# A change to a kernel

A Trainium2 kernel in raw Bass. Each change is traced through the code before it is run; then its result is given, and at the end why.

## The inputs

From the reference program:

~~~python
kernel_name = 'mk_gps_d1_gnn_r8_a39a78'
~~~

The reference program's inputs, by name, type and shape:

~~~text
x: float32 [6250, 256]
src: int32 [100000]
dst: int32 [100000]
L0_gnn_W: float32 [256, 256]
L0_gnn_conv_bias: float32 [256]
L0_gnn_ln_weight: float32 [256]
L0_gnn_ln_bias: float32 [256]
L0_gnn_prelu_a: float32 [1]
L0_mix_t: float32 [4]
L0_mix_w_qkv: float32 [256, 384]
L0_mix_mem_kv: float32 [2, 4, 32, 4]
L0_mix_w_out: float32 [128, 256]
L0_mix_b_out: float32 [256]
L0_mix_g_out: float32 [256]
L0_mix_g_pre: float32 [256]
L0_ffn_gamma: float32 [256]
L0_ffn_beta: float32 [256]
L0_ffn_Wr: float32 [256, 8]
L0_ffn_br: float32 [8]
L0_ffn_W1: float32 [8, 256, 512]
L0_ffn_b1: float32 [8, 512]
L0_ffn_W2: float32 [8, 512, 256]
L0_ffn_b2: float32 [8, 256]
~~~

## The kernel

This version passes the check below. Parts that the changes do not touch are left out, as marked.

~~~python
import concourse.bass as bass
from concourse import mybir
from contextlib import ExitStack
f32, i32, bf16, f16 = mybir.dt.float32, mybir.dt.int32, mybir.dt.bfloat16, mybir.dt.float16
i16 = mybir.dt.int16
ALU, ACT, AX = mybir.AluOpType, mybir.ActivationFunctionType, mybir.AxisListType
P = 128
N, E, D = 6250, 100000, 256
NX, HID, EPS = 8, 512, 1e-5
HEADS, DH, MEM = 4, 32, 4
KC = D // P
HC = HID // P
T = -(-N // P)
TAIL = N - (T - 1) * P
NP = T * P
GC = 4
GE = GC * P
NG = -(-E // GE)
GH = NG // 2
WIN = 96
# ... lines 21 to 26 stand in the diff
DW = 8
DLIM = P - DW
MD = ND * GC
GQ = NG - ND
FIRST = (1 - GQ) % 4
ZR = 6
WC = 2
NWC = -(-T // WC)
ACCW = N + P
assert ACCW >= (N // WIN + 1) * WIN and ND < GH and NG == 2 * GH and NG == 4 * T and NC % (2 * OHC) == 0 and T % 4 == 1
# ... lines 37 to 40 left out
assert (NTILE - 1) % 4 == 0
IB = 7
NB = 7
assert 2 * T == 2 * NB * IB
ZS = 16
UN = 4
U = T // UN
W1ROW = KC * HID + HC
def build(nc, a_x, a_src, a_dst, a_gw, a_cb, a_lnw, a_lnb, a_pre, a_wqkv, a_mk, a_mv, a_wout, a_bout,
          a_gout, a_gpre, a_gamma, a_beta, a_wr, a_br, a_w1, a_w2, a_b2, a_out):
# ... lines 51 to 53 left out
    with ExitStack() as ctx:
        def sb(name, shape, dt=f32):
            return ctx.enter_context(nc.sbuf_tensor(name, shape, dt))
        def semaphore(phase, name):
            phase.append(nc.alloc_semaphore(name))
            return phase[-1]
# ... lines 60 to 63 left out
        R2 = sb("R2", [P, KC * NP])
        R3 = sb("R3", [P, KC * ACCW])
        RG = sb("RG", [P, 4 * W1ROW])
        x_all = R1[:, 0:T * D].rearrange("p (t f) -> p t f", f=D)
        zT = R2[:, :].rearrange("p (k n) -> p k n", k=KC)
        y_all = x_all
        o_all = x_all
        adj = [R1[:, b * T * P:(b + 1) * T * P].rearrange("p (j n) -> p j n", n=P) for b in range(2)]
        def o_tile(t):
            return zT[:, :, bass.ds(t * P, P)]
# ... lines 74 to 76 left out
        grows = RG[:, 0:16 * D].rearrange("p (s f) -> p s f", f=D)
        dstrel = sb("dstrel", [P, NG + 1, GC])
        dslow = R1[:, 0:NC].rearrange("p (g c) -> p g c", c=GC)
        gw = RG[:, 4 * D:6 * D].rearrange("p (k n) -> p k n", k=KC)
        cbias, lnw, lnb = (RG[:, k * D:(k + 1) * D] for k in (6, 7, 8))
        stats = RG[:, 9 * D:9 * D + 6 * T].rearrange("p (t s) -> p t s", s=6)
        mv = RG[:, 9 * D + 6 * T:9 * D + 8 * T].rearrange("p (t s) -> p t s", s=2)
# ... lines 84 to 99 left out
        valid = sb("valid", [P, 1])
        negbig = sb("negbig", [P, 1])
        wqkv = sb("wqkv", [P, KC, 384])
        gpre = sb("gpre", [P, KC])
        gamma = sb("gamma", [P, KC])
        beta = sb("beta", [P, KC])
        wr = sb("wr", [P, KC, NX])
        wout = sb("wout", [P, D])
        cw = wout
        bout = sb("bout", [P, D])
        gout = sb("gout", [P, D])
        pre = sb("pre", [P, 1])
        brr = sb("brr", [P, NX])
        mk = sb("mk", [P, MEM])
        mvv = sb("mvv", [P, MEM])
        deg = sb("deg", [P, T])
        dinv = sb("dinv", [P, T])
        rstd = sb("rstd", [P, T])
        zs_s = sb("zs_s", [P, T])
        zs_b = sb("zs_b", [P, T])
        cq = sb("cq", [P, T])
        x1s = sb("x1s", [P, T])
        x1b = sb("x1b", [P, T])
        ssq = sb("ssq", [P, T])
        sa = sb("sa", [P, T])
        sc = sb("sc", [P, T])
        sd = sb("sd", [P, T])
        slot = sb("slot", [P, 4, D])
# ... lines 128 to 140 left out
            def done(self, ins):
                self.n = self.n + 1
                ins.then_inc(self.s, 1)
                self.eng.wait_ge(self.s, self.n)
# ... lines 145 to 149 left out
        tmpf = R3[:, 5120:6144].rearrange("p (h e) -> p h e", h=2)
        dT = R3[:, 6144:6144 + NC].rearrange("p (g c) -> p g c", c=GC)
        dTi = R3[:, 7000:7000 + NC].bitcast(i32)
        hiI = R3[:, 7800:7800 + NC].bitcast(i32)
        loI = R3[:, 8600:8600 + NC].bitcast(i32)
# ... lines 155 to 164 stand in the diff
        root3, val3, tmp3 = (RG[:, 3560 + 3 * T * k:3560 + 3 * T * (k + 1)] for k in range(3))
        negmean, total_x = sd[:, :], sa[:, :]
        iwin_i = slotb[:, 1, 0:P].bitcast(i32)
        cols = sb("cols", [P, 16])
# ... lines 169 to 173 left out
        TWICE = 2 * FULL - E
        assert 0 <= TWICE < GE
        phase = []
        with nc.Block() as block:
# ... lines 178 to 183 stand in the diff
            dv = semaphore(phase, "p_dve_order")
            pl = semaphore(phase, "p_pool_order")
            rel_ok = semaphore(phase, "p_rel_ready")
            tr_ok = semaphore(phase, "p_transposed")
# ... lines 188 to 191 left out
            oh_ok = semaphore(phase, "p_onehots_ready")
            oh_free = semaphore(phase, "p_onehots_free")
            deg_ok = semaphore(phase, "p_deg_ready")
            slow_ok = semaphore(phase, "p_outside_ready")
            slow_out = semaphore(phase, "p_outside_stored")
            root_in = semaphore(phase, "p_root_in")
            root_ok = semaphore(phase, "p_root_done")
            aff_ok = semaphore(phase, "p_affine_ready")
            z_ok = semaphore(phase, "p_z_ready")
            sum_ok = semaphore(phase, "p_sums")
# ... lines 202 to 205 left out
            def _(sp):
                for src_, dst_, sem_ in ((a_dst, dst_ld, d_in), (a_src, src_ld, e_in)):
                    for h, at in enumerate((0, E - FULL)):
                        sp.dma_start(dst_[0:GH, h, :], src_[at:at + FULL].rearrange("(p e) -> p e", e=GE)).then_inc(sem_, 16)
                sp.wait_ge(pads, 1)
                for k in range(7):
                    lo, hi = 7 * k, min(7 * k + 7, T - 1)
# ... lines 213 to 218 stand in the diff
                    sp.wait_ge(z_ok, q * 4 + 4)
                    sp.dma_start(table[bass.ds(q * (4 * P), 4 * P), :].rearrange("(t p) f -> p t f", p=P),
                                 zslot[:, 4 * h:4 * h + 4, :]).then_inc(tw[h], 16)
                with nc.sync.Fori(0, T // ZS) as i:
                    for h in range(4):
                        write(i * 4 + h, h)
                sp.wait_ge(z_ok, T)
                sp.dma_start(table[(T - 1) * P:N, :], zslot[0:TAIL, 0, :]).then_inc(tw[0], 16)
                for h in range(4):
# ... lines 228 to 269 stand in the diff
                    for u in range(UN):
# ... lines 271 to 277 stand in the diff
                        act.wait_ge(tw[h], turn * 16)
                        act.wait_ge(zt_ps, q * 4 - 12)
                    for u in range(4):
                        act.activation(zslot[:, 4 * h + u, :],
                                       x_all[:, bass.ds(q * 4 + u, 1), :].rearrange("p a f -> p (a f)"),
                                       ACT.Identity, bias=zs_b[:, bass.ds(q * 4 + u, 1)],
                                       scale=zs_s[:, bass.ds(q * 4 + u, 1)]).then_inc(z_ok, 1)
                for h in range(4):
                    z_tiles(h, h, 0)
                with nc.scalar.Fori(1, T // ZS) as i:
# ... lines 288 to 291 left out
                act.activation(zslot[:, 0, :], x_all[:, T - 1, :], ACT.Identity, bias=zs_b[:, T - 1:T],
                               scale=zs_s[:, T - 1:T]).then_inc(z_ok, 1)
            @block.gpsimd
            def _(pool):
                n = 0
                def step(ins):
                    nonlocal n
                    n += 1
                    ins.then_inc(pl, 1)
                    pool.wait_ge(pl, n)
                step(nc.gpsimd.memset(ident[:, :], 0.0))
                step(nc.gpsimd.affine_select(out=ident[:, :], in_=ident[:, :], compare_op=ALU.not_equal, fill=1.0,
                                             base=0, pattern=[[-1, P]], channel_multiplier=1))
                pool.sem_inc(const, 1)
                step(nc.gpsimd.iota(iox[:, :, :], pattern=[[1, P], [0, OHC]], base=0, channel_multiplier=0,
                                    allow_small_or_imprecise_dtypes=True))
                step(nc.gpsimd.iota(iwin_i, pattern=[[1, P]], base=0, channel_multiplier=0))
                step(nc.gpsimd.tensor_copy(iwin[:, :], iwin_i))
                pool.sem_inc(const, 1)
                step(nc.gpsimd.memset(ones[:, :], 1.0))
                step(nc.gpsimd.affine_select(out=tri[:, :], in_=ones[:, :], compare_op=ALU.is_gt, fill=0.0,
                                             base=0, pattern=[[1, P]], channel_multiplier=-1))
                step(nc.gpsimd.affine_select(out=valid[:, :], in_=ones[:, 0:1], compare_op=ALU.is_gt, fill=0.0,
                                             base=TAIL, pattern=[[0, 1]], channel_multiplier=-1))
                step(nc.gpsimd.memset(inblk, 0.0))
                for a, b in DBLK:
                    step(nc.gpsimd.tensor_copy(inblk[:, a:b], ident[:, a:a + 1].to_broadcast([P, b - a])))
                step(nc.gpsimd.affine_select(out=isd[:, 0:1], in_=ones[:, 0:1], compare_op=ALU.is_gt, fill=0.0,
                                             base=ND, pattern=[[0, 1]], channel_multiplier=-1))
                step(nc.gpsimd.affine_select(out=isd[:, 1:2], in_=ones[:, 0:1], compare_op=ALU.is_ge, fill=float(WIN // DW),
                                             base=-ND, pattern=[[0, 1]], channel_multiplier=1))
                pool.sem_inc(const, 1)
# ... lines 324 to 330 stand in the diff
                    pool.wait_ge(zt_ok, t + 5)
                    nc.gpsimd.tensor_copy(acc[:, :, bass.ds(t * P, P)], zT[:, :, bass.ds(t * P, P)]).then_inc(pl, 1)
                with nc.gpsimd.Fori(0, U) as i:
                    for u in range(0, UN, 2):
                        own_rows(i * UN + u)
                pool.wait_ge(zt_ok, T + 4)
                nc.gpsimd.tensor_copy(acc[:, :, (T - 1) * P:N], zT[:, :, (T - 1) * P:N]).then_inc(pl, 1)
# ... lines 338 to 344 stand in the diff
                    if n == 1:
                        pe.wait_ge(const, 3)
                        pe.wait_ge(least_ok, 1)
                        nc.tensor.matmul(ps[6][0:GH, 500:501], inblk[0:GH, 0:GH], least[0:GH, 0:1], start=True,
# ... lines 349 to 358 left out
                pe.wait_ge(tr_ev, 1)
                for k in range(GC + 1):
                    last = nc.tensor.transpose(ps[0][0:1, k * GH:(k + 1) * GH], cols[0:GH, 4 + k:5 + k],
                                               ident[0:GH, 0:GH])
# ... lines 363 to 371 stand in the diff
                        last.then_inc(oh_free, 1)
                nc.tensor.matmul(ps[7][:, 0:T], zeroB, zeroB[:, 0:T], start=False, stop=True).then_inc(deg_ok, 1)
                def flip(t, u):
                    pe.wait_ge(z_ok, t + 1)
# ... lines 376 to 380 left out
                with nc.tensor.Fori(0, T // ZS) as i:
# ... lines 382 to 385 left out
            def _(v):
                nc.vector.memset(x_all[:, T - 1, :], 0.0).then_inc(pads, 1)
                nc.vector.memset(dstrel[:, NG, :], -1.0)
                nc.vector.memset(zeroB, 0.0).then_inc(oh_ok, 1)
                ch = Chain(v, dv)
                v.wait_ge(d_in, 16 * 2)
                h = slice(0, GH)
# ... lines 393 to 404 left out
                ch.done(nc.vector.tensor_scalar(cut[h, :], cols[h, 4:8], float(DLIM), None, ALU.is_gt))
# ... lines 406 to 415 left out
                v.wait_ge(e_in, 16 * 2)
                ch.done(nc.vector.tensor_copy(srcf[h, :, :], src_ld[h, :, :]))
                v.sem_inc(rel_ok, 1)
                ch.done(nc.vector.tensor_scalar(tmpf[h, :, :], dstf[h, :, :], float(N), None, ALU.is_lt))
# ... lines 420 to 428 left out
                ch.done(nc.vector.tensor_copy(hiB, hiI))
                ch.done(nc.vector.tensor_copy(loB, loI))
                v.wait_ge(tr_ev, 4)
                nc.vector.tensor_scalar(slowT[:, 0:ND, :], dstrel[:, 0:ND, :], float(DW), -1e6, ALU.is_lt, ALU.mult)
                ch.done(nc.vector.tensor_scalar(slowT[:, ND:NG, :], dstrel[:, ND:NG, :], float(WIN), -1e6, ALU.is_lt,
# ... lines 434 to 437 left out
                ch.done(nc.vector.tensor_copy(base_i[0:1, :], ps[6][0:1, 0:NG]))
                ch.done(nc.vector.tensor_scalar(off_i[0:1, :, :].rearrange("p c g -> p (c g)"), ps[0][0:1, 0:GC * GH], 0.0,
                                                float(DLIM), ALU.max, ALU.min))
                ch.done(nc.vector.tensor_copy(first_i[0:1, :], ps[0][0:1, GC * GH:(GC + 1) * GH]))
# ... lines 442 to 493 stand in the diff
                    nc.vector.tensor_copy(zT[:, :, bass.ds(t * P, P)],
                                          ps[u][:, 0:D].rearrange("p (k n) -> p k n", k=KC)).then_inc(zt_ok, 1)
                with nc.vector.Fori(0, U) as i:
                    for u in range(UN):
                        if u % 2 == 1:
                            v.wait_ge(zt_ps, i * UN + (u + 1))
                            nc.vector.tensor_copy(acc[:, :, bass.ds((i * UN + u) * P, P)],
                                                  ps[u][:, 0:D].rearrange("p (k n) -> p k n", k=KC))
                        keep(i * UN + u, u)
                keep(T - 1, 0)
        over(phase)
        rs = cq
# ... lines 506 to 514 left out
        spare = slot[:, 2:4, :].rearrange("p s f -> p (s f)")
        hotk = [ohk[:, 0, :], ohk[:, 1, :], spare[:, 0:196].bitcast(bf16), spare[:, 196:392].bitcast(bf16)]
        hots = [ohs[:, 0, :], ohs[:, 1, :], ohs[:, 2, :], spare[:, 392:392 + P // 2].bitcast(bf16)]
        xring = [slot[:, 0, :], slot[:, 1, :], slotb[:, 0, :]]
# ... lines 519 to 531 left out
        def share(q, lo, hi, n):
            if not lo <= q < hi:
                return range(0)
            return range(n * (q - lo) // (hi - lo), n * (q - lo + 1) // (hi - lo))
# ... lines 536 to 538 left out
        def chunks(q):
            for (g0, g1), lo, hi in zip(DBLK, BUILT, BUILT[1:]):
                for m in share(q, lo, hi, (g1 - g0) * GC):
# ... lines 542 to 548 left out
        def block_of(m):
            return next(b for b, (g0, g1) in enumerate(DBLK) if m < g1 * GC)
        phase = []
        with nc.Block() as block:
# ... lines 553 to 587 left out
            sq_ok = semaphore(phase, "a_o_squared")
# ... lines 589 to 592 left out
            root_in = semaphore(phase, "a_root_in")
            root_ok = semaphore(phase, "a_root_done")
# ... lines 595 to 597 left out
            def _(sp):
# ... lines 599 to 618 left out
                sp.dma_start(cbias, a_cb.unsqueeze(0).to_broadcast([P, D])).then_inc(late, 16)
                sp.dma_start(lnw, a_lnw.unsqueeze(0).to_broadcast([P, D])).then_inc(late, 16)
                sp.wait_ge(pe_done, GQ - 1)
                sp.dma_start(lnb, a_lnb.unsqueeze(0).to_broadcast([P, D])).then_inc(late, 16)
                sp.wait_ge(late, 16 * 4)
            @block.gpsimd
            def _(pool):
                for q in range(GQ):
                    if q >= 4:
                        pool.wait_ge(pe_done, q - 3)
                    for c in range(GC):
                        s = 4 * ((q + FIRST) % 4) + c
                        nc.gpsimd.indirect_dma_start(
                            out=grows[:, s, :], out_offset=None, in_=table,
                            in_offset=bass.IndirectOffsetOnAxis(ap=srci[:, ND + q, c:c + 1], axis=0),
                        ).then_inc(got[s], 16)
            @block.tensor
            def _(pe):
# ... lines 637 to 670 left out
                def keys(t):
                    if t >= 2:
                        pe.wait_ge(k_max, t - 1)
                    for k in range(KC):
                        last = nc.tensor.matmul(psA[t % 2][:, 0:P], zT[:, k, t * P:(t + 1) * P], wqkv[:, k, P:2 * P],
                                                start=k == 0, stop=k == KC - 1)
                    last.then_inc(k_ps, 1)
                def keys_values(t):
# ... lines 679 to 681 left out
                    for k in range(KC):
                        last = nc.tensor.matmul(psA[t % 2], zT[:, k, t * P:(t + 1) * P], wqkv[:, k, P:3 * P],
# ... lines 684 to 690 left out
                def queries(t):
                    if t >= 1:
                        pe.wait_ge(q_sub, t)
                    for k in range(KC):
                        last = nc.tensor.matmul(psQ, zT[:, k, t * P:(t + 1) * P], wqkv[:, k, 0:P],
# ... lines 696 to 707 left out
                def attention(q, r):
# ... lines 709 to 713 left out
                    if q == A1 + 1 and r == 2:
# ... lines 715 to 718 left out
                        nc.tensor.transpose(psA[0][0:MEM, P:2 * P], mvv[:, :], ident[:, :]).then_inc(mid_pe, 1)
# ... lines 720 to 731 left out
                    if q == C1 + 2 and r == 2:
                        pe.wait_ge(mid_dve, 5)
                        nc.tensor.matmul(psO, cnT, wout[:, :], start=True, stop=True).then_inc(mid_pe, 1)
# ... lines 735 to 754 left out
            def _(act):
                def wipe(b, j, n):
                    return act.activation(adj[b % 2][:, j:j + n, :], iwin[:, :].unsqueeze(1).to_broadcast([P, n, P]),
                                          ACT.Copy, scale=0.0)
                def wipe_used(b, zc):
                    lo, n = zc * WC, min(WC, T - zc * WC)
                    act.wait_ge(z_used, b * T + lo + n)
                    wipe(b, lo, n).then_inc(clear, 1)
                def values(t):
# ... lines 764 to 766 left out
                    act.activation(vsl[:, t % 2, 0:P], psA[t % 2][:, P:2 * P], ACT.Copy,
                                   scale=cq[:, t:t + 1]).then_inc(v_ok, 1)
                def keys_exp(t):
                    act.activation(esl[:, t % 2, :], ksl[:, t % 2, :], ACT.Exp).then_inc(ex_ok, 1)
                def q_power(t):
                    act.wait_ge(q_sub, t + 1)
                    act.activation(qsl[:, t % 2, :], qsl[:, t % 2, :], ACT.Exp, scale=cq[:, t:t + 1]).then_inc(q_exp, 1)
                def qt_out(t):
# ... lines 775 to 777 left out
                    act.activation(qtl[:, t % 2, :], psT, ACT.Copy).then_inc(qt_ok, 1)
                def square(t):
                    act.wait_ge(o_ok, t + 1)
                    act.activation(halved(junk), o_tile(t), ACT.Square,
                                   accum_out=ssq[:, t:t + 1]).then_inc(sq_ok, 1)
                    act.wait_ge(sq_ok, t + 1)
                def x_plus_norm(t):
                    act.wait_ge(xs_in[t % XR], t // XR * 16 + 16)
                    act.activation(xring[t % XR], xring[t % XR], ACT.Identity, scale=x1s[:, t:t + 1],
                                   bias=x1b[:, t:t + 1]).then_inc(xb_ok, 1)
                for b in range(2):
                    wipe(b, 0, T).then_inc(clear, 1)
                def block_out(b):
                    act.wait_ge(z_used, (b + 1) * T)
                    act.activation(block_rows(b), halved(psD[:, 0:D]), ACT.Copy).then_inc(blk_cp, 1)
                for q in range(GQ):
# ... lines 794 to 798 left out
                    for r in range(4):
# ... lines 800 to 804 left out
                        if q == A1 and r == 2:
                            act.wait_ge(m_ok, 1)
                            act.activation(emk, mk[:, :], ACT.Exp, bias=negM).then_inc(mem_ok, 1)
# ... lines 808 to 818 left out
                        if q == B1 and r == 0:
                            square(T - 1)
                            act.wait_ge(root_in, 1)
                            act.activation(sa[:, :], sc[:, :], ACT.Sqrt).then_inc(root_ok, 1)
# ... lines 823 to 825 left out
            def _(v):
                ch = Chain(v, dv)
                def onehots(q):
                    if q >= 2:
                        v.wait_ge(pe_done, q - 1)
                    nc.vector.tensor_tensor(
                        S_t[:, q % 2, :, :], dstrel[:, ND + q, :].unsqueeze(2).to_broadcast([P, GC, WIN]),
                        iwin[:, 0:WIN].unsqueeze(1).to_broadcast([P, GC, WIN]), ALU.is_equal).then_inc(s_ok, 1)
                def add(q, blocks):
# ... lines 835 to 840 left out
                    win = acc[:, :, bass.ds(at, WIN)]
                    nc.vector.tensor_tensor(win, win, window(q % 2), ALU.add).then_inc(acc_ok, 1)
                def add_block(b, groups):
# ... lines 844 to 846 left out
                    win = acc[:, :, bass.ds(at, P)]
                    nc.vector.tensor_tensor(win, win, halved(psD[:, D:2 * D]), ALU.add).then_inc(blk_ok, 1)
                def chunk_onehots(m):
                    if m >= 4:
                        v.wait_ge(cnt_ps, m - 3)
                    nc.vector.tensor_scalar(hotk[m % 4], iokey[:, :], key[:, m:m + 1], None, ALU.is_equal)
                    nc.vector.tensor_scalar(hots[m % 4], iokey[:, 0:P], slo[:, m:m + 1], None,
                                            ALU.is_equal).then_inc(key_ok, 1)
                def chunk_add(m):
# ... lines 856 to 862 left out
                    win = adj[b % 2][:, :, bass.ds(at, DW)]
                    nc.vector.tensor_tensor(win, win, psK[m % 2][:, 0:T * DW].rearrange("p (j w) -> p j w", w=DW),
                                            ALU.add).then_inc(cnt_ok, 1)
                def keys_max(t):
                    v.wait_ge(k_ps, t + 1)
                    scale = cq[:, t:t + 1]
# ... lines 869 to 875 left out
                def keys_less_max(t):
# ... lines 877 to 879 left out
                    nc.vector.scalar_tensor_tensor(ksl[:, t % 2, :], psA[t % 2][:, 0:P], cq[:, t:t + 1], mrow, ALU.mult,
# ... lines 881 to 890 left out
                def query_less_max(t):
                    v.wait_ge(q_top, t + 1)
                    nc.vector.tensor_tensor(heads(qsl[:, t % 2, :]), heads(psQ),
                                            top(t).unsqueeze(2).to_broadcast([P, HEADS, DH]),
# ... lines 895 to 898 left out
                def query_inverse(t):
                    v.wait_ge(q_sum, t + 1)
                    nc.vector.reciprocal(tot(t), tot(t)).then_inc(q_inv, 1)
                def query_norm(t):
# ... lines 903 to 905 left out
                    nc.vector.tensor_tensor(heads(ksl[:, t % 2, :]), heads(qsl[:, t % 2, :]),
                                            tot(t).unsqueeze(2).to_broadcast([P, HEADS, DH]), ALU.mult).then_inc(q_n, 1)
                def out_row(t):
                    v.wait_ge(o_ps, t + 1)
                    nc.vector.tensor_tensor(o_tile(t), halved(psO), halved(bout[:, :]), ALU.add).then_inc(o_ok, 1)
                def attention_norm(t):
                    nc.vector.scalar_tensor_tensor(o_tile(t), o_tile(t), rs[:, t:t + 1], halved(gout[:, :]), ALU.mult,
# ... lines 913 to 917 left out
                def attention(q, r):
                    for t in quarter(share(q, A0, A1, T), r):
                        keys_max(t)
                    if q == A1 and r == 2:
# ... lines 922 to 925 left out
                        ch.done(nc.vector.tensor_reduce(small[:, 2:3], mk[:, :], AX.X, ALU.max))
# ... lines 927 to 941 left out
                    if q == C1 and r == 2:
                        v.wait_ge(cx_ok, T)
                        ch.done(nc.vector.reciprocal(small[:, 3:4], psC[:, P:P + 1]))
# ... lines 945 to 975 left out
                    if q == B1 and r == 0:
                        v.wait_ge(sq_ok, T)
                        ch.done(nc.vector.tensor_scalar(sc[:, :], ssq[:, :], 1e-24, None, ALU.max))
                        v.sem_inc(root_in, 1)
                    if q == B1 + 1 and r == 0:
                        v.wait_ge(root_ok, 1)
# ... lines 982 to 1027 left out
        phase = []
        with nc.Block() as block:
# ... lines 1030 to 1034 left out
            sum_ok = semaphore(phase, "s_added")
# ... lines 1036 to 1045 left out
            def _(pool):
                flag = nc.gpsimd.value_load(flag_i[0:1, 0:1], min_val=0, max_val=1)
                with nc.gpsimd.If(flag > 0):
                    with nc.gpsimd.Fori(0, NG) as g:
                        pool.wait_ge(sum_ok, g * SW + 1)
# ... lines 1051 to 1079 left out
            def _(v):
                v.sem_inc(sum_ok, 1)
                flag = nc.vector.value_load(flag_i[0:1, 0:1], min_val=0, max_val=1)
                with nc.vector.If(flag > 0):
                    v.wait_ge(slow_in, 16)
                    with nc.vector.Fori(0, NG) as g:
# ... lines 1086 to 1089 left out
                        with nc.vector.Fori(0, SW) as w:
                            nc.vector.tensor_tensor(S_t[:, 0, :, :], dcur.unsqueeze(2).to_broadcast([P, GC, WIN]),
                                                    iwin[:, 0:WIN].unsqueeze(1).to_broadcast([P, GC, WIN]),
                                                    ALU.is_equal).then_inc(hot_ok, 1)
                            v.wait_ge(hot_ok, g * SW + w + 1)
                            nc.vector.tensor_scalar(dcur, dcur, float(-WIN), None, ALU.add).then_inc(dv, 1)
# ... lines 1096 to 1099 left out
                            v.sem_inc(sum_ok, 1)
# ... lines 1101 to 1152 left out
        w_in = [semaphore(expert_phase, f"e_w{k}") for k in range(4)]
        phase = []
        with nc.Block() as block:
# ... lines 1156 to 1159 left out
            root_in = semaphore(phase, "r_root_in")
            root_ok = semaphore(phase, "r_root_done")
# ... lines 1162 to 1169 left out
            st_ok = semaphore(phase, "r_stats")
# ... lines 1171 to 1197 left out
            def _(sp):
# ... lines 1199 to 1201 left out
                sp.dma_start(b2s.rearrange("p e f -> p (e f)"), a_b2.unsqueeze(0).to_broadcast([P, NX * D])).then_inc(b2_in, 16)
                def keep_rows(h):
                    lo, n = 4 * h, min(4, T - 4 * h)
                    sp.wait_ge(n_ok, lo + n)
# ... lines 1206 to 1208 left out
                    else:
                        sp.dma_start(table[lo * P:N, :], n_rows[0:TAIL, 4 * (h % NR), :]).then_inc(keep[h % NR], 16)
# ... lines 1211 to 1213 left out
                for t in range(2):
                    e = nc.sync.value_load(eid_i[0:1, t:t + 1], min_val=0, max_val=NX - 1)
                    sp.dma_start(w1r[:, t, :], a_w1[bass.ds(e, 1), :, :].rearrange("a p f -> (a p) f")).then_inc(w_in[t], 16)
# ... lines 1217 to 1292 left out
            def _(act):
                act.wait_ge(root_in, 1)
                act.activation(small[:, 30:31], small[:, 31:32], ACT.Sqrt).then_inc(root_ok, 1)
                def negative(t):
# ... lines 1297 to 1299 left out
                    act.activation(slotb[:, t % 2, :], slot[:, t % 2, :], ACT.Relu, scale=-1.0).then_inc(ng_ok, 1)
                def flipped(t):
# ... lines 1302 to 1304 left out
                    act.activation(slot[:, 2 + t % 2, :], psF[t % 2][:, 0:D], ACT.Copy).then_inc(f_ok, 1)
# ... lines 1306 to 1310 left out
                act.wait_ge(root_in, 2)
                act.activation(sa[:, :], sc[:, :], ACT.Sqrt).then_inc(root_ok, 1)
                act.wait_ge(aff, 1)
                def norm(t):
# ... lines 1315 to 1317 left out
                    act.activation(n_rows[:, t % (4 * NR), :], o_all[:, t, :], ACT.Identity, scale=zs_s[:, t:t + 1],
                                   bias=zs_b[:, t:t + 1]).then_inc(n_ok, 1)
# ... lines 1320 to 1327 left out
            def _(pool):
                nc.gpsimd.tensor_copy(betas, beta[:, :].unsqueeze(2).to_broadcast([P, KC, P])).then_inc(g_ok, 1)
# ... lines 1330 to 1336 left out
                def residual(t):
                    pool.wait_ge(v_ok, t + 1)
                    nc.gpsimd.tensor_tensor(o_tile(t), o_tile(t), halved(slot[:, t % 2, :]), ALU.add).then_inc(xa_ok, 1)
# ... lines 1340 to 1342 left out
            def _(v):
# ... lines 1344 to 1393 left out
                v.sem_inc(root_in, 1)
                v.wait_ge(root_ok, 1)
# ... lines 1396 to 1420 left out
                def x_stats(t):
                    v.wait_ge(x_ok, t + 1)
                    nc.vector.bn_stats(stats[:, t, :], o_all[:, t, :]).then_inc(st_ok, 1)
                def x_stats_joined(t):
                    v.wait_ge(st_ok, t + 1)
# ... lines 1426 to 1436 left out
                mean, var = mv[:, :, 0], mv[:, :, 1]
                ch.done(nc.vector.tensor_scalar(sc[:, :], var, 1.0 + EPS, EPS * EPS, ALU.mult, ALU.add))
                v.sem_inc(root_in, 1)
                v.wait_ge(root_ok, 2)
# ... lines 1441 to 1510 left out
                def place(r):
# ... lines 1512 to 1515 left out
                    nc.vector.tensor_tensor(hi1[r % 2], hi16[:, here].unsqueeze(1).to_broadcast(wide), iox16[:, 0:NTILE, :],
                                            ALU.is_equal).then_inc(pl_hot, 1)
# ... lines 1518 to 1550 left out
        phase = expert_phase
        with nc.Block() as block:
            x_in = [semaphore(phase, f"e_x{k}") for k in range(4)]
# ... lines 1554 to 1563 left out
            def _(sp):
                def fetch(t, s):
                    e = nc.sync.value_load(eid_i[0:1, bass.ds(t, 1)], min_val=0, max_val=NX - 1)
                    sp.wait_ge(h_ok, t + 1)
                    sp.dma_start(w1r[:, s, :], a_w1[bass.ds(e, 1), :, :].rearrange("a p f -> (a p) f")).then_inc(w_in[s], 16)
# ... lines 1569 to 1572 left out
                for s in range(4):
                    sp.wait_ge(w_in[s], 16 * (LOOPS + (1 if s < 2 else 0)))
            @block.tensor
            def _(pe):
                pe.sem_inc(u_ok, 2)
                pe.sem_inc(y_ps, 2)
                def flip(t, s, turn):
                    pe.wait_ge(x_in[s], turn * 16 + 16)
# ... lines 1581 to 1585 left out
                def hidden(t, s, turn):
                    pe.wait_ge(w_in[s], turn * 16 + 16)
# ... lines 1588 to 1656 left out
            def _(pool):
                def gather(t):
                    pool.wait_ge(u_ok, max(t - 1, 1))
                    nc.gpsimd.indirect_dma_start(
                        out=xr[:, t % 4, :], out_offset=None, in_=table,
                        in_offset=bass.IndirectOffsetOnAxis(ap=gat[:, t:t + 1], axis=0)).then_inc(x_in[t % 4], 16)
# ... lines 1663 to 1669 left out
                for t in range(NTILE):
                    if t + 4 < NTILE:
                        gather(t + 4)
                    elif t + 4 == NTILE:
                        pool.wait_ge(u_ok, NTILE - 1)
                        nc.gpsimd.indirect_dma_start(
                            out=xr[:, 1, :], out_offset=None, in_=table,
                            in_offset=bass.IndirectOffsetOnAxis(ap=gat[:, 0:1], axis=0)).then_inc(x_in[1], 16)
# ... lines 1678 to 1684 left out
        phase = []
        with nc.Block() as block:
# ... lines 1687 to 1719 left out
            def _(act):
                with nc.scalar.Fori(0, T // RS) as i:
                    for s in range(RS):
                        act.wait_ge(ok, i * RS + (s + 1))
                        act.dma_start(a_out[bass.ds((i * RS + s) * P, P), :], pairs[:, s, 0:D]).then_inc(stored[s], 16)
# ... lines 1725 to 1757 left out
~~~

## The check

Each version is built for the chip and then run in the instruction-level simulator with its race detector on. The run must end, and the outputs must be finite and agree with the reference within bounds. A version can fail by a data race, a semaphore race, a deadlock, NaN or inf, wrong values, a read of memory that it has not written, or a refusal by the build. The simulator fills memory that was never written with NaN and refuses most reads of bytes that still belong to an earlier tile. The race detector takes semaphore waits and drains, with what follows from them, as order. Queue order serves between TensorE's matmuls and transposes, except in the row-tile case below; on another engine it does not order a compute instruction's write after an earlier compute instruction's read, whatever the distance. It also counts as data races, when nothing orders them, two engines on one PSUM bank and 32-partition quadrant, reads included; two matmuls from different row tiles of one tiling mode into one bank and quadrant; and two Pool instructions in which different Q7 cores both read or both write the same 16 partitions, the cores being counted from each operand's start partition. A wait on an engine's compute instruction covers its earlier compute instructions. Most reads of SBUF or PSUM bytes last written under another tensor's name are refused, padding included.

## Change 1, to the kernel above

~~~diff
--- before.py
+++ after.py
@@ -21,6 +21,8 @@
 NC = NG * GC
 OHC = 14
 OHB = NC // OHC
+OHR = 4
+assert OHB % OHR == 0
 DBLK = ((0, 27), (27, 38), (38, 46), (46, 53), (53, 59), (59, 65), (65, 70))
 ND = DBLK[-1][1]
 NDB = len(DBLK)
@@ -155,10 +157,10 @@
         hiB = R3[:, 9400:9400 + NC // 2].bitcast(bf16)
         loB = R3[:, 9800:9800 + NC // 2].bitcast(bf16)
         iox = RG[:, 0:P * OHC // 2].bitcast(bf16).rearrange("p (j c) -> p j c", c=OHC)
-        ohlo = [RG[:, 1000 + 1300 * k:1000 + 1300 * k + P * OHC // 2].bitcast(bf16)
-                .rearrange("p (j c) -> p j c", c=OHC) for k in range(2)]
-        ohhi = [RG[:, 1900 + 1300 * k:1900 + 1300 * k + T * OHC // 2].bitcast(bf16)
-                .rearrange("p (j c) -> p j c", c=OHC) for k in range(2)]
+        ohlo = [R2[:, 1250 * k:1250 * k + P * OHC // 2].bitcast(bf16).rearrange("p (j c) -> p j c", c=OHC)
+                for k in range(OHR)]
+        ohhi = [R2[:, 1250 * k + 900:1250 * k + 900 + T * OHC // 2].bitcast(bf16).rearrange("p (j c) -> p j c", c=OHC)
+                for k in range(OHR)]
         slowT = R3[:, 10200:10200 + NC].rearrange("p (g c) -> p g c", c=GC)
         zeroB = slotb[:, 0, 0:P // 2].bitcast(bf16)
         zslot = RG[:, 0:ZS * D].rearrange("p (s f) -> p s f", s=ZS)
@@ -178,6 +180,9 @@
             pads = semaphore(phase, "p_pads")
             d_in = semaphore(phase, "p_dst_in")
             e_in = semaphore(phase, "p_src_in")
+            st_sum = semaphore(phase, "p_variance")
+            st_inv = semaphore(phase, "p_stat_inverse")
+            st_ok = semaphore(phase, "p_stats_ready")
             x_in = [semaphore(phase, f"p_x_in{k}") for k in range(7)]
             w_in = semaphore(phase, "p_weights_in")
             const = semaphore(phase, "p_const")
@@ -213,6 +218,20 @@
                     sp.dma_start(x_all[:, lo:hi, :],
                                  a_x[lo * P:hi * P, :].rearrange("(t p) f -> p t f", p=P)).then_inc(x_in[k], 16)
                 sp.dma_start(x_all[0:TAIL, T - 1, :], a_x[(T - 1) * P:N, :]).then_inc(x_in[6], 16)
+                for d_, s_ in (
+                    (wqkv[:, :, :], a_wqkv.rearrange("(k p) n -> p k n", p=P)),
+                    (gpre[:, :], a_gpre.rearrange("(p k) -> p k", k=KC)),
+                    (gamma[:, :], a_gamma.rearrange("(p k) -> p k", k=KC)),
+                    (beta[:, :], a_beta.rearrange("(p k) -> p k", k=KC)),
+                    (wr[:, :, :], a_wr.rearrange("(k p) n -> p k n", p=P)),
+                    (wout[:, :], a_wout),
+                    (bout[:, :], a_bout.unsqueeze(0).to_broadcast([P, D])),
+                    (gout[:, :], a_gout.unsqueeze(0).to_broadcast([P, D])),
+                    (pre[:, :], a_pre.unsqueeze(0).to_broadcast([P, 1])),
+                    (brr[:, :], a_br.unsqueeze(0).to_broadcast([P, NX])),
+                    (mk[:, :], a_mk), (mvv[:, :], a_mv),
+                ):
+                    sp.dma_start(d_, s_).then_inc(w_in, 16)
                 sp.wait_ge(slow_ok, 1)
                 sp.dma_start(outside, slowT.rearrange("p g c -> p (g c)")).then_inc(slow_out, 16)
                 def write(q, h):
@@ -228,42 +247,27 @@
                     sp.wait_ge(tw[h], 16 * (T // ZS + (1 if h == 0 else 0)))
             @block.scalar
             def _(act):
-                act.wait_ge(e_in, 16 * 2)
-                for d_, s_ in (
-                    (wqkv[:, :, :], a_wqkv.rearrange("(k p) n -> p k n", p=P)),
-                    (gpre[:, :], a_gpre.rearrange("(p k) -> p k", k=KC)),
-                    (gamma[:, :], a_gamma.rearrange("(p k) -> p k", k=KC)),
-                    (beta[:, :], a_beta.rearrange("(p k) -> p k", k=KC)),
-                    (wr[:, :, :], a_wr.rearrange("(k p) n -> p k n", p=P)),
-                    (wout[:, :], a_wout),
-                    (bout[:, :], a_bout.unsqueeze(0).to_broadcast([P, D])),
-                    (gout[:, :], a_gout.unsqueeze(0).to_broadcast([P, D])),
-                    (pre[:, :], a_pre.unsqueeze(0).to_broadcast([P, 1])),
-                    (brr[:, :], a_br.unsqueeze(0).to_broadcast([P, NX])),
-                    (mk[:, :], a_mk), (mvv[:, :], a_mv),
-                ):
-                    act.dma_start(d_, s_).then_inc(w_in, 16)
                 for n, dest in enumerate((dT, dstrel, srci)):
                     for h in range(2):
                         act.wait_ge(tr_ok, 2 * n + h + 1)
                         act.activation(dest[:, h * GH:(h + 1) * GH, :].rearrange("p g c -> p c g"),
                                        ps[2 * n + h][:, 0:GC * GH].rearrange("p (c g) -> p c g", c=GC),
                                        ACT.Copy).then_inc(tr_ev, 1)
-                for k in range(7):
-                    act.wait_ge(x_in[k], 16 * (2 if k == 6 else 1))
-                def sums(t, u):
-                    act.activation(slot[:, u, :], x_all[:, bass.ds(t, 1), :].rearrange("p a f -> p (a f)"),
-                                   ACT.Copy, accum_out=total_x[:, bass.ds(t, 1)]).then_inc(sum_ok, 1)
-                    act.wait_ge(sum_ok, t + 1)
+                def sums(t):
+                    if t % 7 == 0 and t // 7 < 7:
+                        act.wait_ge(x_in[t // 7], 16 * (2 if t // 7 == 6 else 1))
+                    if t >= UN:
+                        act.wait_ge(sum_ok, t - UN + 1)
+                    act.activation(slot[:, t % UN, :], x_all[:, t, :], ACT.Copy,
+                                   accum_out=total_x[:, t:t + 1]).then_inc(sum_ok, 1)
                 def squares(t, u):
+                    act.wait_ge(sum_ok, t + (T + 2 - UN))
                     act.activation(slot[:, u, :], x_all[:, bass.ds(t, 1), :].rearrange("p a f -> p (a f)"),
                                    ACT.Square, bias=negmean[:, bass.ds(t, 1)],
                                    accum_out=ssq[:, bass.ds(t, 1)]).then_inc(sum_ok, 1)
-                    act.wait_ge(sum_ok, t + (T + 2))
-                with nc.scalar.Fori(0, U) as i:
-                    for u in range(UN):
-                        sums(i * UN + u, u)
-                sums(T - 1, 0)
+                for t in range(T):
+                    sums(t)
+                act.wait_ge(sum_ok, T)
                 act.activation(negmean, total_x, ACT.Copy, scale=-1.0 / D).then_inc(sum_ok, 1)
                 act.wait_ge(sum_ok, T + 1)
                 with nc.scalar.Fori(0, U) as i:
@@ -271,7 +275,9 @@
                         squares(i * UN + u, u)
                 squares(T - 1, 0)
                 act.wait_ge(root_in, 1)
-                act.activation(root3, val3, ACT.Sqrt).then_inc(root_ok, 1)
+                act.activation(root3[:, 0:2 * T], val3[:, 0:2 * T], ACT.Sqrt).then_inc(root_ok, 1)
+                act.wait_ge(root_in, 2)
+                act.activation(root3[:, 2 * T:3 * T], deg[:, :], ACT.Sqrt).then_inc(root_ok, 1)
                 act.wait_ge(aff_ok, 1)
                 def z_tiles(q, h, turn):
                     if not (isinstance(turn, int) and turn == 0):
@@ -324,7 +330,32 @@
                 step(nc.gpsimd.iota(iokey_i, pattern=[[1, T * DW]], base=0, channel_multiplier=0))
                 step(nc.gpsimd.tensor_copy(iokey[:, :], iokey_i))
                 pool.sem_inc(const, 1)
-                pool.wait_ge(deg_ok, 1)
+                var, two = sc[:, :], slice(0, 2 * T)
+                pool.wait_ge(sum_ok, 2 * T + 1)
+                step(nc.gpsimd.tensor_scalar(var, ssq[:, :], 1.0 / D, None, ALU.mult))
+                step(nc.gpsimd.tensor_scalar(val3[:, 0:T], var, EPS, None, ALU.add))
+                pool.sem_inc(st_sum, 1)
+                pool.wait_ge(st_inv, 1)
+                step(nc.gpsimd.tensor_tensor(val3[:, T:2 * T], val3[:, T:2 * T], var, ALU.mult))
+                step(nc.gpsimd.tensor_scalar(val3[:, T:2 * T], val3[:, T:2 * T], float(D), 1e-24, ALU.mult, ALU.max))
+                pool.sem_inc(root_in, 1)
+                pool.wait_ge(w_in, 16 * 12)
+                for k in range(KC):
+                    step(nc.gpsimd.tensor_scalar(wqkv[:, k, :], wqkv[:, k, :], gpre[:, k:k + 1], None, ALU.mult))
+                step(nc.gpsimd.tensor_scalar(negbig[:, :], valid[:, :], 1e30, -1e30, ALU.mult, ALU.add))
+                pool.wait_ge(st_inv, 2)
+                step(nc.gpsimd.tensor_tensor(tmp3[:, two], root3[:, two], root3[:, two], ALU.mult))
+                step(nc.gpsimd.tensor_tensor(tmp3[:, two], tmp3[:, two], val3[:, two], ALU.mult))
+                step(nc.gpsimd.tensor_scalar(tmp3[:, two], tmp3[:, two], -0.5, 1.5, ALU.mult, ALU.add))
+                step(nc.gpsimd.tensor_tensor(rstd[:, :], root3[:, 0:T], tmp3[:, 0:T], ALU.mult))
+                step(nc.gpsimd.tensor_tensor(x1b[:, :], negmean, rstd[:, :], ALU.mult))
+                pool.sem_inc(st_ok, 1)
+                step(nc.gpsimd.tensor_tensor(cq[:, :], root3[:, T:2 * T], tmp3[:, T:2 * T], ALU.mult))
+                step(nc.gpsimd.tensor_scalar(x1s[:, :], rstd[:, :], 1.0, None, ALU.add))
+                step(nc.gpsimd.tensor_scalar(cq[:, :], cq[:, :], float(D) ** 0.5, None, ALU.mult))
+                pool.wait_ge(aff_ok, 1)
+                step(nc.gpsimd.tensor_tensor(sc[:, :], deg[:, :], dinv[:, :], ALU.mult))
+                step(nc.gpsimd.tensor_tensor(cq[:, :], cq[:, :], sc[:, :], ALU.mult))
                 pool.wait_ge(slow_out, 16)
                 nc.gpsimd.memset(acc[:, :, N:ACCW], 0.0).then_inc(pl, 1)
                 def own_rows(t):
@@ -338,7 +369,7 @@
                 pool.wait_ge(pl, n + 2 + U * UN // 2)
             @block.tensor
             def _(pe):
-                pe.sem_inc(oh_free, 2)
+                pe.sem_inc(oh_free, OHR)
                 pe.sem_inc(zt_ok, 4)
                 pe.wait_ge(const, 1)
                 for n, arr in enumerate((dstf, relf, srcf)):
@@ -363,9 +394,9 @@
                 last.then_inc(bt_ok, 1)
                 pe.wait_ge(oh_ok, 1)
                 nc.tensor.matmul(ps[7][:, 0:T], zeroB, zeroB[:, 0:T], start=True, stop=False)
-                with nc.tensor.Fori(0, OHB // 2) as i:
-                    for k in range(2):
-                        pe.wait_ge(oh_ok, i * 2 + (k + 2))
+                with nc.tensor.Fori(0, OHB // OHR) as i:
+                    for k in range(OHR):
+                        pe.wait_ge(oh_ok, i * OHR + (k + 2))
                         for c in range(OHC):
                             last = nc.tensor.matmul(ps[7][:, 0:T], ohlo[k][:, :, c], ohhi[k][:, :, c],
                                                     start=False, stop=False)
@@ -442,52 +473,40 @@
                 ch.done(nc.vector.tensor_reduce(small[0:1, 0:1], ps[6][0:1, NG:2 * NG], AX.X, ALU.max))
                 ch.done(nc.vector.tensor_scalar(flag_i[0:1, :], small[0:1, 0:1], float(WIN), None, ALU.is_ge))
                 v.wait_ge(const, 2)
-                order = ch.n
-                with nc.vector.Fori(0, OHB // 2) as i:
-                    for k in range(2):
-                        m = i * 2 + k
-                        v.wait_ge(oh_free, m + 1)
-                        lo = loB[:, bass.ds(m * OHC, OHC)].unsqueeze(1)
-                        hi = hiB[:, bass.ds(m * OHC, OHC)].unsqueeze(1)
-                        nc.vector.tensor_tensor(ohlo[k], lo.to_broadcast([P, P, OHC]), iox, ALU.is_equal)
-                        nc.vector.tensor_tensor(ohhi[k], hi.to_broadcast([P, T, OHC]), iox[:, 0:T, :],
-                                                ALU.is_equal).then_inc(oh_ok, 1)
-                def rsqrt3(outs):
-                    v.sem_inc(root_in, 1)
-                    v.wait_ge(root_ok, 1)
-                    ch.done(nc.vector.reciprocal(root3, root3))
-                    ch.done(nc.vector.tensor_tensor(tmp3, root3, root3, ALU.mult))
-                    ch.done(nc.vector.tensor_tensor(tmp3, tmp3, val3, ALU.mult))
-                    ch.done(nc.vector.tensor_scalar(tmp3, tmp3, -0.5, 1.5, ALU.mult, ALU.add))
-                    for k, out in enumerate(outs):
-                        piece = slice(k * T, (k + 1) * T)
-                        ch.done(nc.vector.tensor_tensor(out, root3[:, piece], tmp3[:, piece], ALU.mult))
-                ch.n = order
-                v.wait_ge(sum_ok, 2 * T + 1)
-                var = sc[:, :]
-                ch.done(nc.vector.tensor_scalar(var, ssq[:, :], 1.0 / D, None, ALU.mult))
-                ch.done(nc.vector.tensor_scalar(val3[:, 0:T], var, EPS, None, ALU.add))
+                def onehots(m, k):
+                    v.wait_ge(oh_free, m + 1)
+                    lo = loB[:, bass.ds(m * OHC, OHC)].unsqueeze(1)
+                    hi = hiB[:, bass.ds(m * OHC, OHC)].unsqueeze(1)
+                    nc.vector.tensor_tensor(ohlo[k], lo.to_broadcast([P, P, OHC]), iox, ALU.is_equal)
+                    nc.vector.tensor_tensor(ohhi[k], hi.to_broadcast([P, T, OHC]), iox[:, 0:T, :],
+                                            ALU.is_equal).then_inc(oh_ok, 1)
+                with nc.vector.Fori(0, OHB // OHR - 2) as i:
+                    for k in range(OHR):
+                        onehots(i * OHR + k, k)
+                v.wait_ge(st_sum, 1)
                 ch.done(nc.vector.reciprocal(val3[:, T:2 * T], val3[:, 0:T]))
-                ch.done(nc.vector.tensor_tensor(val3[:, T:2 * T], val3[:, T:2 * T], var, ALU.mult))
-                ch.done(nc.vector.tensor_scalar(val3[:, T:2 * T], val3[:, T:2 * T], float(D), 1e-24, ALU.mult,
-                                                ALU.max))
+                v.sem_inc(st_inv, 1)
+                for k in range(OHR):
+                    onehots(OHB - 2 * OHR + k, k)
+                v.wait_ge(root_ok, 1)
+                ch.done(nc.vector.reciprocal(root3[:, 0:2 * T], root3[:, 0:2 * T]))
+                v.sem_inc(st_inv, 1)
+                for k in range(OHR):
+                    onehots(OHB - OHR + k, k)
                 v.wait_ge(deg_ok, 1)
+                inv, fix = root3[:, 2 * T:3 * T], tmp3[:, 2 * T:3 * T]
                 ch.done(nc.vector.tensor_scalar(deg[:, :], ps[7][:, 0:T], 1.0, None, ALU.add))
-                ch.done(nc.vector.tensor_copy(val3[:, 2 * T:3 * T], deg[:, :]))
-                rsqrt3((rstd[:, :], cq[:, :], dinv[:, :]))
+                v.sem_inc(root_in, 1)
+                v.wait_ge(root_ok, 2)
+                ch.done(nc.vector.reciprocal(inv, inv))
+                ch.done(nc.vector.tensor_tensor(fix, inv, inv, ALU.mult))
+                ch.done(nc.vector.tensor_tensor(fix, fix, deg[:, :], ALU.mult))
+                ch.done(nc.vector.tensor_scalar(fix, fix, -0.5, 1.5, ALU.mult, ALU.add))
+                ch.done(nc.vector.tensor_tensor(dinv[:, :], inv, fix, ALU.mult))
+                v.wait_ge(st_ok, 1)
                 ch.done(nc.vector.tensor_tensor(zs_s[:, :], rstd[:, :], dinv[:, :], ALU.mult))
-                ch.done(nc.vector.tensor_tensor(zs_b[:, :], negmean, zs_s[:, :], ALU.mult))
+                ch.done(nc.vector.tensor_tensor(zs_b[:, :], x1b[:, :], dinv[:, :], ALU.mult))
                 v.sem_inc(aff_ok, 1)
-                ch.done(nc.vector.tensor_tensor(sc[:, :], deg[:, :], dinv[:, :], ALU.mult))
-                ch.done(nc.vector.scalar_tensor_tensor(cq[:, :], cq[:, :], float(D) ** 0.5, sc[:, :], ALU.mult,
-                                                       ALU.mult))
-                ch.done(nc.vector.tensor_scalar(x1s[:, :], rstd[:, :], 1.0, None, ALU.add))
-                ch.done(nc.vector.tensor_tensor(x1b[:, :], negmean, rstd[:, :], ALU.mult))
-                v.wait_ge(const, 4)
-                ch.done(nc.vector.tensor_scalar(negbig[:, :], valid[:, :], 1e30, -1e30, ALU.mult, ALU.add))
-                v.wait_ge(w_in, 16 * 12)
-                for k in range(KC):
-                    ch.done(nc.vector.tensor_scalar(wqkv[:, k, :], wqkv[:, k, :], gpre[:, k:k + 1], None, ALU.mult))
                 v.wait_ge(slow_out, 16)
                 def keep(t, u):
                     v.wait_ge(zt_ps, t + 1)
~~~

### Trace

1. The diff, hunk by hunk.
- Constants: `OHR = 4`, with an assert that 56 batches divide by 4.
- One-hot buffers: `ohlo`/`ohhi` move from two slots in RG to four slots in R2.
- Semaphores: `st_sum`, `st_inv` and `st_ok` are added.
- SP: the twelve weight loads on `w_in` move here.
- ACT: the weight loads go, `sums` is unrolled, `squares` waits are relaxed, and the square root is split over `root_in` 1 and 2.
- Pool: statistics arithmetic on `val3`, `root3`, `tmp3`, `rstd`, `cq`, `x1s`, `x1b`, `wqkv`, `negbig`.
- PE: `oh_free` is seeded with 4, and the loop is 14 trips of 4.
- DVE: batches run as 48 + 4 + 4 with reciprocals between, followed by a shorter degree chain and `aff_ok`.

2. Constants: T = 49, NG = 196, NC = 784, OHB = 56. R2 has 2*6272 = 12544 columns. One slot has `ohlo` 896 wide and `ohhi` 49*14/2 = 343 wide at +900. Slot 3 ends at 3750+900+343 = 4993, and each slot ends at 1243 < 1250. The slots are disjoint and inside R2. Some other R2 views may stand in lines left out.

3. Does the ring hold? DVE batch m waits `oh_free` >= m+1. At m = 0..3 the seed 4 suffices. At m = 4 it needs 5, which is batch 0 consumed, the previous user of slot 0. At m = 55 it needs 56, so batch 51 is consumed. PE waits `oh_ok` >= i*4+k+2: batch 0 needs 2 (the zeroB memset plus batch 0), and batch 55 needs 13*4+3+2 = 57 = 1+56. `Fori(0, 12)` covers 0..47, then 48..51 and 52..55. The counts match. zT in R2 is written by `keep` only after DVE passes `deg_ok`, which follows all the one-hot matmuls.

4. ACT sums: tile t waits `sum_ok` >= t-3, which is tile t-4 done with the same slot. `x_in` is awaited at t = 0, 7, ..., 42, the last with 32; t = 48 lies under x_in[6]. Then come `sum_ok` >= 49, negmean, and 50. Squares at tile t wait t+47, while the square of t-4 leaves 50+(t-4)+1 = t+47. For t = 0..3 the wait at 50 already orders the slots. Pool waits 99 = 2T+1, the last square. This closes.

5. Is `root_in` a semaphore race, since Pool and DVE both increment it? Pool's increment is the first. DVE's comes after `v.wait_ge(root_ok, 1)`, which ACT fires after its wait for `root_in` 1. ACT then waits 2, which needs both. The order is fixed.

6. Statistics handoffs. Pool writes val3[0:T], waits on `pl`, and increments `st_sum`; DVE takes the reciprocal into val3[T:2T] and raises `st_inv` to 1. Pool finishes val3 and raises `root_in`; ACT writes root3[0:2T] and raises `root_ok`; DVE inverts in place and raises `st_inv` to 2; Pool computes tmp3. Each link is a completed instruction followed by an increment. No cycle appears: PE needs only one-hots, and SP issues the weights before its `slow_ok` wait. All Pool operands are in SBUF. The PSUM degree row is read by DVE, so the engine rule on PSUM is respected.

7. The weight loads lose the `e_in` wait. Their destinations are separate tensors, and Pool awaits `w_in` = 192 = 12 loads before it scales wqkv. `negbig` needs `valid`, which Pool itself wrote and waited for.

8. Pool used to wait `deg_ok` before the `acc[:, :, N:ACCW]` memset. Now it waits `aff_ok`, which DVE raises after `deg_ok`. The old order is kept through the longer chain.

9. Lifetime of RG scratch. `root3, val3, tmp3` are 147 columns each from 3560: root3 = 3560..3706, val3 = 3707..3853, tmp3 = 3854..4000. `zslot = RG[:, 0:ZS * D]` is 0..4095, so slot 14 is 3584..3839 and slot 15 is 3840..4095. The z phase therefore writes over the scratch. Are all scratch reads finished before ACT starts z?

10. DVE part: inv and fix are consumed into dinv under `ch.done` before `aff_ok`, so those reads are ordered. Pool part, after `pool.sem_inc(st_ok, 1)`: `step(nc.gpsimd.tensor_tensor(cq[:, :], root3[:, T:2 * T], tmp3[:, T:2 * T], ALU.mult))`. It reads RG 3609..3657, inside slot 14, and 3903..3951, inside slot 15.

11. Does anything order that read before ACT? ACT's chain is `act.wait_ge(aff_ok, 1)`. `aff_ok` is incremented by DVE after `v.wait_ge(st_ok, 1)`, and `st_ok` is raised before the cq read is issued. In `z_tiles(h, h, 0)` the turn is 0, so the branch with the `tw` and `zt_ps` waits is skipped for all four h. At h = 3, u = 2 and 3, ACT writes slots 14 and 15 with no further wait. ACT never waits on `pl`. Pool's later waits (`aff_ok`, `slow_out`, `zt_ok`) order Pool behind others, not ACT behind Pool. The Trainium skill's overview page says the engines are independent streams that synchronise only through semaphores, so this Pool read and the ACT writes are unordered.

12. Could timing hide it? The read would likely finish well before the fifteenth z tile, since two DVE operations and fourteen ACTIVATEs come between, so the numbers would probably be right. The check counts only waits and drains with their consequences, and none covers the cq read. Before the change, `rsqrt3` finished every scratch read on DVE ahead of `aff_ok`; the move to Pool took that away for the middle third.

13. Remaining Pool tail: x1s reads rstd, then cq is scaled, and sc = deg*dinv follows `aff_ok`. These are separate tensors that ACT's z pass does not write. DVE's zs_b reads x1b, completed before `st_ok`. No further fault appears.

14. Weighing: rings, counts and the shared `root_in` close. The Pool read of root3/tmp3 after `st_ok` against ACT's first-turn writes to zslot 14 and 15 has no ordering edge on any schedule. The forecast is a data-race report in RG in the first phase, ahead of any value comparison.

Verdict before the run: it fails with a data race (chance of passing: 5 in 100).

### Result

The version failed with a data race.

~~~text
RaceCondition: Single-core race (core 0)
WRITE(RG) without proper synchronization with prior op READ(RG) which is Pool instruction #38, but this WRITE is only synchronized with Pool instructions through #37.
Prior Instruction I-725 :  PL TensorTensor out=[dt.float32@cq_set:[[49, 128], [1, 49]]] in=[dt.float32@RG_set+3609:[[4112, 128], [1, 49]], dt.float32@RG_set+3903:[[4112, 128], [1, 49]]] op=AluOpType.mult  update:S[p_pool_order]++1
Current Instruction I-366 : ACT Activation out=[dt.float32@RG_set+3584:[[4112, 128], [1, 256]]] in=[dt.float32@R1_set+3584:[[12544, 128], [1, 256]], dt.float32@zs_b_set+14:[[49, 128], [1, 1]], dt.float32@zs_s_set+14:[[49, 128], [1, 1]], 0] func=ActivationFunctionType.Identity  update:S[p_z_ready]++1
~~~

## Trying a fix

Steps 10 and 11 found it: Pool #38 is the `cq` product reading RG at 3609 and 3903, and ACT's write at 3584 is `zslot` 14, covered only through #37. `st_ok` must follow that read, since `aff_ok` already waits for it.

~~~diff
--- before.py
+++ after.py
@@ -350,6 +350,6 @@
                 step(nc.gpsimd.tensor_tensor(rstd[:, :], root3[:, 0:T], tmp3[:, 0:T], ALU.mult))
                 step(nc.gpsimd.tensor_tensor(x1b[:, :], negmean, rstd[:, :], ALU.mult))
+                step(nc.gpsimd.tensor_tensor(cq[:, :], root3[:, T:2 * T], tmp3[:, T:2 * T], ALU.mult))
                 pool.sem_inc(st_ok, 1)
-                step(nc.gpsimd.tensor_tensor(cq[:, :], root3[:, T:2 * T], tmp3[:, T:2 * T], ALU.mult))
                 step(nc.gpsimd.tensor_scalar(x1s[:, :], rstd[:, :], 1.0, None, ALU.add))
                 step(nc.gpsimd.tensor_scalar(cq[:, :], cq[:, :], float(D) ** 0.5, None, ALU.mult))
~~~

`step` waits for the `cq` product before `st_ok` rises, and DVE waits for `st_ok` before `aff_ok`, so ACT's writes to slots 14 and 15 follow the last Pool read of the scratch. The later Pool steps read only separate tensors. No count changes, and no wait cycle arises. The remaining risk is a fault the first report hid, such as another R2 view in left-out lines. Chance of passing: 88 in 100.

The patched version passed the check.

The run confirms the ordering under the check; the patched version was not run on a chip. The patch cures the fault by adding one Pool product and its `pl` wait to the path to `aff_ok`, and gives up that product's overlap with DVE's `zs_s` and `zs_b`. "`st_ok` must follow that read" is too strong: a separate semaphore raised after the product and awaited by ACT would also do. No other printed place needs the same mend.

## Why change 1 failed

The rule comes from the code and the message: ACT may overwrite RG scratch only after a wait that covers Pool's last read of it. In the kernel before the change, `rsqrt3` did these reads on DVE under `ch.done`, before `aff_ok`.

On a chip the order is equally missing. The read has a lead of two DVE operations and fourteen ACTIVATEs, so wrong values would be rare; not run.

The trace in hindsight. The forecast was right. Step 11 decided it, on the footing of steps 9 and 10, and all three hold.

The result settles the doubt of step 12: the checker objects whatever the timing. The patched version's pass shows that the ring of four, the split of `root_in` and the scratch reads that remain hold under the check. Step 2 left unseen R2 views open; that pass closes them for the check. Step 10's slot 15 overlap is real by the same arithmetic, though the message shows only the write to slot 14. The trace named no second fault, and none showed once this one was mended.

To carry over. When arithmetic on scratch that a later phase overwrites moves to another engine, check that its last read of the scratch, not just the results the consumer needs, completes before an increment that the overwriting engine waits for, directly or through another engine.
